# A change to a kernel

A Trainium2 kernel in raw Bass. Each change is traced through the code before it is run; then its result is given, and at the end why.

## The inputs

From the reference program:

~~~python
kernel_name = 'mk_flamingo_gated_d1_seqx_r4_92b591'
~~~

The reference program's inputs, by name, type and shape:

~~~text
x: float32 [8, 100, 1024]
ctx_4096: float32 [8, 361, 1024]
g_xattn: float32 [1]
g_ffn: float32 [1]
L0_ffn_W_gate: float32 [1024, 8]
L0_ffn_b_gate: float32 [8]
L0_ffn_W_e: float32 [8, 1024, 1024]
L0_ffn_b_e: float32 [8, 1024]
~~~

## The kernel

This version passes the check below. Parts that the changes do not touch are left out, as marked.

~~~python
from contextlib import ExitStack
import concourse.bass as bass
from concourse import mybir
F32 = mybir.dt.float32
F32R = mybir.dt.float32r
F16 = mybir.dt.float16
I32 = mybir.dt.int32
ALU = mybir.AluOpType
ACT = mybir.ActivationFunctionType
AX = mybir.AxisListType
P = 128
EPS = 1e-5
TOP_K = 2
STATIC_TILES = 2
FAR = 1000
def gated_block(nc, x, ctx_kv, g_xattn, g_ffn, w_gate, b_gate, w_e, b_e, out):
    B, Q, D = x.shape
    KV = ctx_kv.shape[1]
    E = w_gate.shape[1]
    H = w_e.shape[2]
    KD = D // P
    HB = H // 2
    N_TOK = B * Q
    KV_T = [(a, min(P, KV - a)) for a in range(0, KV, P)]
    LAST = len(KV_T) - 1
    MAX_TILES = -(-N_TOK // P)
    OVER = MAX_TILES - STATIC_TILES
    COLS = E * MAX_TILES
    assert out.shape[0] == N_TOK + P and H == D and E == KD and B % 2 == 0 and E % 2 == 0
    assert N_TOK < FAR
    es = ExitStack()
    with es:
        def sb(name, shape, dt=F32, stack=es):
            return stack.enter_context(nc.sbuf_tensor(name, shape, dt))
        def sem(name):
            return es.enter_context(nc.semaphore(name))
        hn_rows = nc.dram_tensor("hn_rows", [N_TOK + P, D], F32, kind="Internal").ap()
        ident = sb("ident", [P, P])
        before = sb("before", [Q, Q], F16)
        ones = sb("ones", [Q, Q], F16)
# ... lines 41 to 44 left out
        tok_far = sb("tok_far", [Q, B])
        spare_row = sb("spare_row", [P, 1])
        used_shift = sb("used_shift", [P, 1])
        seed_bits = sb("seed_bits", [Q, B + 1], I32)
# ... lines 49 to 51 left out
        gx = sb("gx", [P, 1])
        gf = sb("gf", [P, 1])
        tgx = sb("tgx", [P, 1])
        tgf = sb("tgf", [P, 1])
# ... lines 56 to 61 stand in the diff
        wl = [sb("wl0", [P, KD, H], F32R), None]
        att = ExitStack()
        ctx_t = [sb(f"ctx{p}", [P, len(KV_T), D], stack=att) for p in range(2)]
        ctx_h = sb("ctx_h", [P, len(KV_T), D], F32R, stack=att)
        ctx_l = sb("ctx_l", [P, len(KV_T), D], F32R, stack=att)
        kT = sb("kT", [P, KD, KV], stack=att)
        x_all = sb("x_all", [Q, B, D], stack=att)
        normed = sb("normed", [Q, D], stack=att)
        qT = sb("qT", [P, KD, Q], stack=att)
        probs = sb("probs", [Q, KV], stack=att)
        probsT_h = sb("probsT_h", [P, len(KV_T), Q], F32R, stack=att)
        probsT_l = sb("probsT_l", [P, len(KV_T), Q], F32R, stack=att)
        hnT = sb("hnT", [P, KD, Q], stack=att)
        stats = sb("stats", [Q, B + 1, 2, 6], stack=att)
        mean_var = sb("mean_var", [Q, B + 1, 2], stack=att)
        var_eps = sb("var_eps", [Q, B + 1], stack=att)
        neg_half = sb("neg_half", [Q, B + 1], stack=att)
        half_bits = sb("half_bits", [Q, B + 1], I32, stack=att)
        guess = [sb(f"guess{j}", [Q, B + 1], stack=att) for j in range(NEWTON)]
        guess_sq = sb("guess_sq", [Q, B + 1], stack=att)
        inv_std = sb("inv_std", [Q, B + 1], stack=att)
        shift = sb("shift", [Q, B + 1], stack=att)
# ... lines 84 to 93 left out
        chosen_sum = sb("chosen_sum", [Q, E], F16, stack=att)
        slot_of = sb("slot_of", [Q, E], stack=att)
        picked = sb("picked", [Q, TOP_K, E], stack=att)
        slot_i = sb("slot_i", [Q, TOP_K], I32, stack=att)
        slot_col_i = sb("slot_col_i", [Q, TOP_K], I32, stack=att)
        slot_row_i = sb("slot_row_i", [Q, TOP_K], I32, stack=att)
# ... lines 100 to 103 left out
        slot_acc = sb("slot_acc", [P, COLS], stack=att)
        used = sb("used", [P, COLS], stack=att)
        over_f = sb("over_f", [1, E], stack=att)
        over_i = sb("over_i", [1, E], I32, stack=att)
        over_e = sb("over_e", [1, E], stack=att)
# ... lines 109 to 119 stand in the diff
        xl_over = sb("xl_over", [P, KD, P], F32R)
        bias = sb("bias", [P, H])
        ps = [es.enter_context(nc.psum_tensor(f"ps{j}", [P, 2 * 512], F32)) for j in range(4)]
        turn_bank = [ps[j // 2][:, 512 * (j % 2):512 * (j % 2) + 512] for j in range(4)]
        score_ps = ps[2][0:Q, 0:KV]
        rank_ps = ps[2][0:Q, 368:368 + E]
        count_ps = ps[2][0:Q, 384:384 + E]
        probsT_ps = ps[2][:, 512:512 + len(KV_T) * Q]
# ... lines 128 to 134 stand in the diff
        s_tanh = sem("tanh_ready")
        s_tgf = sem("tgf_half_ready")
        s_zero = sem("spare_rows_zeroed")
        s_x0 = sem("x0_loaded")
# ... lines 139 to 160 left out
        s_h = sem("h_ready")
# ... lines 162 to 164 left out
        s_hnstore = sem("hn_stored")
        s_wh = sem("w_high_ready")
        s_wl = sem("w_low_ready")
        s_wl0 = sem("w_low_ready_first")
        s_wfree = sem("w_used")
# ... lines 170 to 172 left out
        s_sum = sem("chosen_summed")
        s_slot = sem("slot_step")
        s_tok_col = sem("tok_col_ready")
        s_slots_ps = sem("slots_ready")
        s_acc = sem("slots_added")
        s_count = sem("counts_ready")
        s_last = sem("table_step")
# ... lines 180 to 185 stand in the diff
        s_xh = [sem(f"x_high_ready{t}") for t in range(2)]
        s_xl = [sem(f"x_low_ready{t}") for t in range(2)]
        s_mm0 = sem("tile0_multiplied")
        s_yev = [sem(f"y_evacuated{t}") for t in range(2)]
        s_y = sem("y_ready")
        s_added = sem("y_added")
# ... lines 192 to 200 left out
        def wait_apart(eng, semaphore, value):
            if not isinstance(value, int):
                value = eng.to_reg(value)
            eng.wait_ge(s_const, 1)
            eng.wait_ge(semaphore, value)
        def of_batch(tile, b):
# ... lines 207 to 212 stand in the diff
        def stage1(eng, step):
            for s in range(3):
                step(s, s % 2)
            with eng.Fori(1, B // 2 - 1) as i:
                step(2 * i + 1, 1)
                step(2 * i + 2, 0)
            for s in range(B - 1, B + 3):
                step(s, s % 2)
        def parts(s):
            if not isinstance(s, int):
                return True, True, True, True
            return s < B, 1 <= s <= B, 2 <= s <= B + 1, s >= 3
        def stage3(eng, expert):
            expert(0, 0, False)
            expert(1, 1, False)
            with eng.Fori(1, E // 2 - 1) as i:
# ... lines 229 to 234 left out
        def group(s, g):
            if not isinstance(s, int):
                return GROUPS * s - 4 + g
            before_s = sum(NEW * (c < B) + 2 * (2 <= c <= B + 1) for c in range(s))
            return before_s + (g if s < B else g - NEW)
        def group_bank(s, g):
            return turn_bank[(group(s, g) if isinstance(s, int) else g) % 4]
        def evacuated(s, g):
            if not isinstance(s, int):
# ... lines 244 to 247 left out
        def _(sp):
# ... lines 249 to 253 left out
            def load_context(b, p):
                sp.dma_start(ctx_t[p][:, 0:LAST, :],
                             ctx_kv[b, 0:P * LAST, :].rearrange("(a p) d -> p a d", p=P)).then_inc(s_ctx[p], 16)
                first, rows = KV_T[LAST]
                sp.dma_start(ctx_t[p][0:rows, LAST, :], ctx_kv[b, first:KV, :]).then_inc(s_ctx[p], 16)
# ... lines 259 to 263 left out
            first, rows = KV_T[LAST]
            for half, cols in enumerate((slice(0, D // 2), slice(D // 2, D))):
                sp.dma_start(ctx_t[0][:, 0:LAST, cols], ctx_kv[0, 0:first, cols].rearrange("(a p) d -> p a d", p=P)
                             ).then_inc(s_ctx0[half], 16)
                sp.dma_start(ctx_t[0][0:rows, LAST, cols], ctx_kv[0, first:KV, cols]).then_inc(s_ctx0[half], 16)
            sp.dma_start(x_all[:, 1:B, :], x[1:B, :, :].rearrange("b q d -> q b d")).then_inc(s_x, 16)
            load_context(1, 1)
            load_parameters()
            for k in range(KD):
                if k == KD - 1:
                    sp.wait_ge(s_zero, 32)
                load_weights(0, k, s_raw0)
            def step(s, p):
                if isinstance(s, int) and (s == 0 or s > B - 2):
# ... lines 278 to 282 left out
            for k in range(KD):
                sp.wait_ge(s_wl0, k + 1)
                load_weights(1, k, s_raw[k])
            for t in range(2):
                sp.wait_ge(s_gath[t], 16)
            sp.wait_ge(s_table, 1)
# ... lines 289 to 298 left out
                weights_of(2 * i + 1, 1)
            weights_of(E - 2, 0)
            sp.wait_ge(s_yev[1], E - 1)
            load_bias(E - 1)
# ... lines 303 to 308 stand in the diff
                if not isinstance(n, int) or n >= 4:
                    pe.wait_ge(s_evac[g % 2], evacuated(s, g) - 2)
                at = 0
                for rows, src in blocks:
                    mm = nc.tensor.transpose(bank[:, at:at + rows], src, ident[0:rows, 0:rows])
                    at += rows
                mm.then_inc(s_turned, 1)
            def step(s, p):
                has_a, has_b, has_c, has_d = parts(s)
                def turn_context(groups):
                    for g in groups:
                        turn(s, g, [(rows, ctx_t[p][0:rows, a, g * P:(g + 1) * P])
                                    for a, (_, rows) in enumerate(KV_T)])
                if has_a:
                    if isinstance(s, int) and s == 0:
# ... lines 324 to 330 left out
                if has_b:
# ... lines 332 to 334 left out
                    for a, (first, rows) in enumerate(KV_T):
                        mm = nc.tensor.transpose(probsT_ps[0:rows, a * Q:(a + 1) * Q],
                                                 probs[:, first:first + rows], ident[0:Q, 0:Q])
                    mm.then_inc(s_pT, 1)
                if has_d:
                    pe.wait_ge(s_chosen, s - 2)
                    if not isinstance(s, int) or s > 3:
                        pe.wait_ge(s_sum, s - 3)
                    nc.tensor.matmul(rank_ps, before[:, :], chosen[:, :], start=True, stop=False)
                    nc.tensor.matmul(rank_ps, ones[:, :], chosen_sum[:, :], start=False, stop=True).then_inc(s_rank, 1)
# ... lines 345 to 349 left out
                if has_b:
                    after(pe, s_h, s - 1)
                    pe.wait_ge(s_pTl, s)
                    pe.wait_ge(s_cl, s)
                    for n in range(2):
                        cols = slice(n * 512, (n + 1) * 512)
                        for a, (_, rows) in enumerate(KV_T):
                            products = ((probsT_h, ctx_h), (probsT_h, ctx_l), (probsT_l, ctx_h))
                            for c, (weights, values) in enumerate(products):
                                mm = nc.tensor.matmul(att_ps[:, cols], weights[0:rows, a, :], values[0:rows, a, cols],
                                                      start=(a == 0 and c == 0), stop=(a == LAST and c == 2))
                    mm.then_inc(s_att, 1)
                if has_c:
# ... lines 363 to 374 stand in the diff
                for k in range(KD):
                    if has_a:
                        mm = nc.tensor.matmul(score_ps, qT[:, k, :], kT[:, k, :], start=(k == 0), stop=(k == KD - 1))
                        if k == KD - 1:
                            mm.then_inc(s_scores, 1)
                    if has_c and k == 2:
# ... lines 381 to 383 left out
                        if has_d:
                            pe.wait_ge(s_acc, s - 2)
                        for j in range(KD):
# ... lines 387 to 411 stand in the diff
                def turn_over(j):
                    pe.wait_ge(o_gath, 16 * (over_before + j) + 16)
                    turn_rows(over_rows).then_inc(o_xT, 1)
                def multiplover_rows(j):
                    n = over_before + j
                    pe.wait_ge(o_xl, n + 1)
                    pe.wait_ge(o_yev, n + 1)
                    for k in range(KD):
                        mm = multiply(xh_over, xl_over, p, k, over_ps)
# ... lines 421 to 434 stand in the diff
                    mm = multiply(xh[0], xl[0], p, k, y_ps[0])
                mm.then_inc(s_mm0, 1)
                with pe.If(over > 0):
                    multiplover_rows(0)
                    with pe.If(over > 1):
                        with pe.Fori(1, OVER) as j:
                            with pe.If(over > j):
# ... lines 442 to 445 left out
                pe.wait_ge(s_xl[1], e + 1)
                after(pe, s_yev[1], e)
                for k in range(KD):
                    multiply(xh[1], xl[1], p, k, y_ps[1]).then_inc(s_wfree, 1)
# ... lines 450 to 456 stand in the diff
            def normalise(b, column, done_sem):
                nc.scalar.activation(normed[:, :], of_batch(x_all, b), ACT.Identity, bias=shift[:, bass.ds(column, 1)],
                                     scale=inv_std[:, bass.ds(column, 1)]).then_inc(done_sem, 1)
            def split_high(k, dst):
                nc.scalar.activation(at_k(dst, k), at_k(raw, k), ACT.Copy).then_inc(s_wh, 1)
# ... lines 462 to 467 stand in the diff
                nc.scalar.activation(tgf[:, :], gf[:, :], ACT.Tanh).then_inc(s_tanh, 1)
                act.wait_ge(s_tanh, 2)
                nc.scalar.mul(tgf_half[:, :], tgf[:, :], 1.0 / TOP_K).then_inc(s_tgf, 1)
            def step(s, p):
                has_a, has_b, has_c, _ = parts(s)
                if has_a and not (isinstance(s, int) and s == 0):
                    turned(s, 2, kT[:, 2, :], KV)
                if has_a:
                    act.wait_ge(s_xln, 1 if isinstance(s, int) and s == 0 else 2)
                    if not isinstance(s, int) or s >= 3:
                        act.wait_ge(s_turned, group(s - 1, NEW + 1) + 1)
                        act.wait_ge(s_hnstore, 16 * (s - 2))
# ... lines 480 to 482 left out
                    for g in range(0 if isinstance(s, int) and s == 0 else 4, KD - 2, 2):
                        turned(s, g, kT[:, g, :], KV)
                if has_b:
                    act.wait_ge(s_pT, s)
                    rows = KV_T[LAST][1]
                    nc.scalar.activation(probsT_h[:, 0:LAST, :].rearrange("p a q -> p (a q)"),
                                         probsT_ps[:, 0:LAST * Q], ACT.Copy)
                    nc.scalar.activation(probsT_h[0:rows, LAST, :], probsT_ps[0:rows, LAST * Q:(LAST + 1) * Q],
                                         ACT.Copy).then_inc(s_pTh, 1)
# ... lines 492 to 494 left out
                if has_c:
                    act.wait_ge(s_hln, s - 1)
                    if has_a:
                        act.wait_ge(s_turned, group(s, KD + 1) + 1)
                    else:
# ... lines 500 to 505 stand in the diff
                    for a, (_, rows) in enumerate(KV_T):
                        nc.scalar.activation(ctx_h[0:rows, a, :], ctx_t[p][0:rows, a, :], ACT.Copy).then_inc(s_ch, 1)
                if isinstance(s, int) and s == 0:
                    parameters()
                if has_b:
                    act.wait_ge(s_raw0, 16 * KD)
                    split_high(s - 1, wh[0])
                if not isinstance(s, int) or s + 1 < B:
                    turned(s + 1, 0, kT[:, 0, :], KV)
                if has_a:
                    act.wait_ge(s_negmax, s + 1)
                    after(act, s_coef, s)
                    nc.scalar.activation(probs[:, :], score_ps, ACT.Exp, bias=neg_max[:, :],
                                         accum_out=prob_sum[:, :]).then_inc(s_probs, 1)
            stage1(act, step)
# ... lines 521 to 535 stand in the diff
                        act.wait_ge(s_wfree, KD * (e - 2) + k + 1)
                    act.wait_ge(s_raw[k], 16 * e)
                    split_high(k, wh[p])
            def expert(e, p, last):
                over = act.value_load(tile_table[0:1, 0, bass.ds(e, 1)], min_val=0, max_val=OVER)
                over_before = act.value_load(tile_table[0:1, 1, bass.ds(e, 1)], min_val=0, max_val=OVER * E)
                def split_over(j):
                    act.wait_ge(o_xT, over_before + j + 1)
                    split_rows(xh_over).then_inc(o_xh, 1)
                if not last:
                    weights(e + 1, 1 - p, range(0, 2))
                split_tile(e, 1)
                if not last:
                    weights(e + 1, 1 - p, range(2, 5))
                with act.If(over > 0):
                    split_over(0)
                if not last:
                    weights(e + 1, 1 - p, range(5, KD))
                with act.If(over > 1):
                    with act.Fori(1, OVER) as j:
                        with act.If(over > j):
                            act.wait_ge(o_mm, over_before + j)
                            split_over(j)
                    act.nop()
# ... lines 560 to 566 stand in the diff
            def measure(b, column):
                rows = of_batch(x_all, b)
                for half in range(2):
                    last = nc.vector.bn_stats(stats[:, column, half, :], rows[:, half * 512:(half + 1) * 512])
                return last
# ... lines 572 to 580 left out
            def newton(link, j, cols):
                r0 = guess[j][:, cols]
                r1 = guess[j + 1][:, cols] if j + 1 < NEWTON else inv_std[:, cols]
                link(nc.vector.tensor_tensor(guess_sq[:, cols], r0, r0, ALU.mult))
                link(nc.vector.tensor_tensor(guess_sq[:, cols], guess_sq[:, cols], neg_half[:, cols], ALU.mult))
                link(nc.vector.scalar_tensor_tensor(out=r1, in0=guess_sq[:, cols], scalar=1.5, in1=r0,
                                                    op0=ALU.add, op1=ALU.mult))
            def norm_and_choose(call, measured=None, cols=None, chosen_batch=None):
                made = [0]
                link = norm_link(call, made)
                choice = chosen_batch is not None
                if measured is not None:
                    link(measured, True)
                if choice:
                    dve.wait_ge(s_logit_ps, chosen_batch + 1)
                    last = nc.vector.tensor_tensor(logit[:, :], logit_ps, bg[0:Q, :], ALU.add)
                    other = logit[:, :].unsqueeze(1).to_broadcast([Q, E, E])
                    own = logit[:, :].unsqueeze(2).to_broadcast([Q, E, E])
                if cols is not None:
# ... lines 600 to 605 left out
                if cols is not None:
                    last = nc.vector.tensor_scalar(var_eps[:, cols], mean_var[:, cols, 1], EPS, None, ALU.add)
                link(last)
                if choice:
                    last = nc.vector.tensor_tensor(tied[:, :, :], tied[:, :, :], lower_e[:, :, :], ALU.mult)
                if cols is not None:
                    nc.vector.tensor_scalar(neg_half[:, cols], var_eps[:, cols], -0.5, None, ALU.mult)
                    last = nc.vector.tensor_scalar(half_bits[:, cols], var_eps[:, cols].bitcast(I32), 1, -1,
                                                   ALU.logical_shift_right, ALU.bitwise_xor)
                link(last, True)
                if cols is not None:
                    last = nc.vector.tensor_tensor(guess[0][:, cols].bitcast(I32), half_bits[:, cols],
                                                   seed_bits[:, cols], ALU.add)
                if choice:
                    last = nc.vector.tensor_tensor(above[:, :, :], above[:, :, :], tied[:, :, :], ALU.add)
                link(last)
                if choice:
                    last = nc.vector.tensor_reduce(place[:, :], above[:, :, :], AX.X, ALU.add)
                if cols is not None:
# ... lines 625 to 627 left out
                if choice:
                    nc.vector.tensor_scalar(chosen[:, :], place[:, :], float(TOP_K), None, ALU.is_lt).then_inc(s_chosen, 1)
                    nc.vector.tensor_tensor(onehot[:, :, :], place[:, :].unsqueeze(1).to_broadcast([Q, TOP_K, E]),
                                            choice_no[:, :, :], ALU.is_equal).then_inc(s_chosen_own, 1)
                if cols is not None:
                    for j in range(1, NEWTON - 1):
                        newton(link, j, cols)
                    assert made[0] == NORM_STEPS - 3
            def finish_norm(call, cols, ready):
                newton(norm_link(call, [NORM_STEPS - 3]), NEWTON - 1, cols)
                nc.vector.scalar_tensor_tensor(out=shift[:, cols], in0=mean_var[:, cols, 0], scalar=-1.0,
                                               in1=inv_std[:, cols], op0=ALU.mult, op1=ALU.mult).then_inc(ready, 1)
            def locate(b):
# ... lines 641 to 647 left out
                link(nc.vector.tensor_tensor(slot_of[:, :], rank_ps, expert_base[:, :], ALU.add))
                dve.wait_ge(s_chosen_own, b + 1)
                link(nc.vector.tensor_tensor(picked[:, :, :], slot_of[:, :].unsqueeze(1).to_broadcast([Q, TOP_K, E]),
                                             onehot[:, :, :], ALU.mult))
                with nc.allow_low_precision(reason="whole numbers below 2**13"):
                    link(nc.vector.tensor_reduce(slot_i[:, :], picked[:, :, :], AX.X, ALU.add))
# ... lines 654 to 657 left out
                assert made[0] == SLOT_STEPS
                for c in range(TOP_K):
                    nc.vector.tensor_scalar(at_row[:, c, :], iota_slot[:, :], slot_row[:, c:c + 1], None, ALU.is_equal)
                    last = nc.vector.tensor_scalar(tok_col[:, c, :], iota_col[:, :], slot_col[:, c:c + 1],
                                                   tok_far[:, bass.ds(b, 1)], ALU.is_equal, ALU.mult)
                last.then_inc(s_tok_col, 1)
                nc.vector.tensor_tensor(chosen_sum[:, :], chosen_sum[:, :], chosen[:, :], ALU.add).then_inc(s_sum, 1)
            def add_slots(b):
# ... lines 666 to 671 stand in the diff
            dve.wait_ge(s_const, 1)
            dve.wait_ge(s_x0, 16)
            norm_and_choose(0, measure(0, 0), slice(0, 1))
            finish_norm(0, slice(0, 1), s_xln)
# ... lines 676 to 681 stand in the diff
                if has_a:
                    for g in range(1, KD - 4, 2):
                        turned(s, g, kT[:, g, :], KV)
                if isinstance(s, int) and s == 1:
                    cols = slice(x_early.start, x_early.stop)
                    norm_and_choose(1, x_measured[0], cols)
                    finish_norm(1, cols, s_xln)
                elif not isinstance(s, int) or 2 <= s <= B + 1:
                    if has_d:
                        wait_apart(dve, s_hn, s - 2)
                    finish_norm(s, columns(s - 1), s_hln)
                if has_a:
                    turned(s, KD - 3, kT[:, KD - 3, :], KV)
                if has_b:
                    dve.wait_ge(s_pTh, s)
                    rows = KV_T[LAST][1]
                    nc.vector.tensor_tensor(probsT_l[:, 0:LAST, :].rearrange("p a q -> p (a q)"), probsT_ps[:, 0:LAST * Q],
                                            probsT_h[:, 0:LAST, :].rearrange("p a q -> p (a q)"), ALU.subtract)
                    nc.vector.tensor_tensor(probsT_l[0:rows, LAST, :], probsT_ps[0:rows, LAST * Q:(LAST + 1) * Q],
                                            probsT_h[0:rows, LAST, :], ALU.subtract).then_inc(s_pTl, 1)
# ... lines 702 to 704 left out
                if has_b:
# ... lines 706 to 709 left out
                    nc.vector.tensor_tensor(coef[:, :], inv_sum[:, :], tgx[0:Q, :], ALU.mult).then_inc(s_coef, 1)
                if isinstance(s, int) and s == 0:
                    dve.wait_ge(s_x, 16)
                    for b in x_early:
                        x_measured[0] = measure(b, b)
                if isinstance(s, int) and s == 1:
                    for b in x_late:
                        measure(b, b)
                if has_d:
                    locate(s - 3)
                if has_b:
                    dve.wait_ge(s_coef, s)
                    dve.wait_ge(s_att, s)
# ... lines 723 to 735 stand in the diff
                    dve.wait_ge(s_scores, s + 1)
                    after(dve, s_probs, s)
                    nc.vector.tensor_reduce(neg_max[:, :], score_ps, AX.X, ALU.max, negate=True).then_inc(s_negmax, 1)
            def split_low(e, k, p):
                dve.wait_ge(s_wh, KD * (e + 1) + k + 1)
                nc.vector.tensor_tensor(at_k(wl[p], k), at_k(raw, k), at_k(wh[p], k), ALU.subtract).then_inc(s_wl, 1)
# ... lines 742 to 747 left out
            dve.wait_ge(s_acc, B)
            link(nc.vector.tensor_scalar(used[:, :], slot_acc[:, :], 0.0, used_shift[:, 0:1], ALU.is_lt, ALU.mult))
            nc.vector.scalar_tensor_tensor(out=slot_token[:, :], in0=slot_acc[:, :], scalar=spare_row[:, 0:1],
                                           in1=used[:, :], op0=ALU.add, op1=ALU.add).then_inc(s_slot_token, 1)
            dve.wait_ge(s_count, 1)
            link(nc.vector.tensor_scalar(over_f[:, :], count_ps[0:1, :], float(-STATIC_TILES * P + P - 1), 0.0,
                                         ALU.add, ALU.max))
# ... lines 755 to 757 left out
            link(nc.vector.tensor_tensor(over_m[:, :, :], lower_e[0:1, :, :],
                                         over_e[:, :].unsqueeze(1).to_broadcast([1, E, E]), ALU.mult))
            link(nc.vector.tensor_reduce(over_b[:, :], over_m[:, :, :], AX.X, ALU.add))
            nc.vector.tensor_copy(tile_table[:, 1, :], over_b[:, :]).then_inc(s_table, 1)
            dve.wait_ge(s_hstore, 16 * B)
# ... lines 763 to 774 stand in the diff
            def finish(banks, dst, evacuated_sem, n, ready):
                nc.vector.tensor_tensor(dst[:, :], banks[:, :], bias[:, :], ALU.add).then_inc(evacuated_sem, 1)
                dve.wait_ge(evacuated_sem, n)
                nc.vector.tensor_scalar(dst[:, :], dst[:, :], 0.0, tgf_half[:, 0:1], ALU.max, ALU.mult
                                        ).then_inc(ready, 1)
            def evacuate(e, t):
                if t == 0:
                    dve.wait_ge(s_mm0, e + 1)
                else:
                    dve.wait_ge(s_wfree, KD * e + KD)
                dve.wait_ge(s_bias, 16 * e + 16)
                if not (isinstance(e, int) and e == 0 and t == 0):
                    dve.wait_ge(s_added, 16 * (2 * e + t))
                finish(y_ps[t], y, s_yev[t], e + 1, s_y)
            def expert(e, p, last):
                over = dve.value_load(tile_table[0:1, 0, bass.ds(e, 1)], min_val=0, max_val=OVER)
                over_before = dve.value_load(tile_table[0:1, 1, bass.ds(e, 1)], min_val=0, max_val=OVER * E)
                def split_over(j):
                    dve.wait_ge(o_xh, over_before + j + 1)
                    split_rows(xl_over, xh_over).then_inc(o_xl, 1)
                def evacuate_over(j):
                    n = over_before + j
                    dve.wait_ge(o_mm, n + 1)
                    finish(over_ps, over_rows, o_yev, n + 2, o_y)
                if not last:
                    weights(e + 1, 1 - p, range(0, 2))
                split_tile(e, 1)
                if not last:
                    weights(e + 1, 1 - p, range(2, 5))
                with dve.If(over > 0):
                    split_over(0)
                evacuate(e, 0)
                if not last:
                    weights(e + 1, 1 - p, range(5, KD))
                with dve.If(over > 0):
                    evacuate_over(0)
                    with dve.If(over > 1):
                        with dve.Fori(1, OVER) as j:
                            with dve.If(over > j):
                                split_over(j)
                                evacuate_over(j)
                        dve.nop()
                    dve.nop()
# ... lines 818 to 824 stand in the diff
            made = [0]
            def link(ins):
                made[0] += 1
# ... lines 828 to 830 left out
            link(g.memset(ident[:, :], 0.0))
# ... lines 832 to 834 left out
            link(g.iota(seed_bits[:, :], [[0, B + 1]], base=SEED_BITS, channel_multiplier=0))
            link(g.memset(ones[:, :], 1.0))
            link(g.memset(chosen_sum[:, :], 0.0))
            link(g.memset(slot_acc[:, :], 0.0))
# ... lines 839 to 842 left out
            link(g.iota(expert_base[:, :], [[MAX_TILES * P, E]], base=0, channel_multiplier=0,
                        allow_small_or_imprecise_dtypes=True))
            link(g.iota(tok_far[:, :], [[Q, B]], base=-FAR, channel_multiplier=1, allow_small_or_imprecise_dtypes=True))
            link(g.iota(spare_row[:, :], [[0, 1]], base=N_TOK, channel_multiplier=1, allow_small_or_imprecise_dtypes=True))
            link(g.iota(used_shift[:, :], [[0, 1]], base=FAR - N_TOK, channel_multiplier=-1,
                        allow_small_or_imprecise_dtypes=True))
            pool.wait_ge(s_const0, made[0])
            link(g.affine_select(out=ident[:, :], in_=ident[:, :], compare_op=ALU.not_equal, fill=1.0, base=0,
# ... lines 851 to 853 left out
            link(g.affine_select(out=lower_e[:, :, :], in_=lower_e[:, :, :], compare_op=ALU.is_gt, fill=0.0, base=0,
                                 pattern=[[1, E], [-1, E]], channel_multiplier=0))
            pool.wait_ge(s_const0, made[0])
# ... lines 857 to 862 stand in the diff
                    wait_apart(pool, s_hn, s - 1)
                    g.dma_start(hn_rows[bass.ds((s - 2) * Q, Q), :], normed[:, :]).then_inc(s_hnstore, 16)
# ... lines 865 to 870 stand in the diff
                        last = g.tensor_tensor(ctx_l[0:rows, a, :], ctx_t[p][0:rows, a, :], ctx_h[0:rows, a, :],
                                               ALU.subtract)
                    last.then_inc(s_cl, 1)
                if has_b:
                    pool.wait_ge(s_wh, s)
                    g.tensor_tensor(at_k(wl[0], s - 1), at_k(raw, s - 1), at_k(wh[0], s - 1),
                                    ALU.subtract).then_inc(s_wl0, 1)
            stage1(pool, step)
            pool.wait_ge(s_slot_token, 1)
# ... lines 880 to 896 stand in the diff
            def add_tile(e, t, p):
                pool.wait_ge(s_y, 2 * e + t + 1)
                if not (isinstance(e, int) and e == 0 and t == 0):
                    wait_apart(pool, s_added, 16 * (2 * e + t))
                add_rows(y, idx_now[:, 2 * p + t:2 * p + t + 1], s_added)
            def expert(e, p, last):
                over = pool.value_load(tile_table[0:1, 0, bass.ds(e, 1)], min_val=0, max_val=OVER)
                over_before = pool.value_load(tile_table[0:1, 1, bass.ds(e, 1)], min_val=0, max_val=OVER * E)
                idx = idx_now[:, 2 * STATIC_TILES:2 * STATIC_TILES + 1]
                def gather_over(j):
                    g.tensor_copy(idx, slot_token[:, bass.ds(e * MAX_TILES + STATIC_TILES + j, 1)]).then_inc(o_idx, 1)
                    wait_apart(pool, o_idx, over_before + j + 1)
                    gather(over_rows, idx, o_gath)
                def add_over(j):
                    n = over_before + j
                    wait_apart(pool, o_y, n + 1)
                    add_rows(over_rows, idx, o_added)
                    wait_apart(pool, o_added, 16 * n + 16)
                with pool.If(over > 0):
                    gather_over(0)
                if not last:
                    gather_tile(e + 1, 0, 1 - p)
                    gather_tile(e + 1, 1, 1 - p)
                add_tile(e, 0, p)
                with pool.If(over > 0):
                    wait_apart(pool, s_added, 32 * e + 16)
                    add_over(0)
                    with pool.If(over > 1):
                        with pool.Fori(1, OVER) as j:
                            with pool.If(over > j):
                                gather_over(j)
                                add_over(j)
# ... lines 929 to 935 stand in the diff
            pool.wait_ge(s_added, 16 * 2 * E)
NEWTON = 3
SEED_BITS = 0x5F3759DF + 1
NORM_STEPS = 5 + 3 * NEWTON
SLOT_STEPS = 5
_INS = ["x", "ctx_4096", "g_xattn", "g_ffn", "L0_ffn_W_gate", "L0_ffn_b_gate", "L0_ffn_W_e", "L0_ffn_b_e"]
def kernel(**inputs):
# ... lines 943 to 947 left out
    for name in _INS:
        a = np.ascontiguousarray(inputs[name])
        arrays[f"in_{name}"] = a
        args.append(nc.dram_tensor(f"in_{name}", a.shape, mybir.dt.from_np(a.dtype), kind="ExternalInput").ap())
# ... lines 952 to 956 left out
~~~

## The check

Each version is built for the chip and then run in the instruction-level simulator with its race detector on. The run must end, and the outputs must be finite and agree with the reference within bounds. A version can fail by a data race, a semaphore race, a deadlock, NaN or inf, wrong values, a read of memory that it has not written, or a refusal by the build. The simulator fills memory that was never written with NaN and refuses most reads of bytes that still belong to an earlier tile. The race detector takes semaphore waits and drains, with what follows from them, as order. Queue order serves between TensorE's matmuls and transposes, except in the row-tile case below; on another engine it does not order a compute instruction's write after an earlier compute instruction's read, whatever the distance. It also counts as data races, when nothing orders them, two engines on one PSUM bank and 32-partition quadrant, reads included; two matmuls from different row tiles of one tiling mode into one bank and quadrant; and two Pool instructions in which different Q7 cores both read or both write the same 16 partitions, the cores being counted from each operand's start partition. A wait on an engine's compute instruction covers its earlier compute instructions. Most reads of SBUF or PSUM bytes last written under another tensor's name are refused, padding included.

## Change 1, to the kernel above

~~~diff
--- before.py
+++ after.py
@@ -56,6 +56,8 @@
         tgf_half = sb("tgf_half", [P, 1])
         tile_table = sb("tile_table", [1, 2, E], I32)
         slot_token = sb("slot_token", [P, COLS], I32)
+        early_flag = sb("early_flag", [1, 1], I32)
+        early_token = sb("early_token", [P, 1], I32)
         idx_now = sb("idx_now", [P, 2 * STATIC_TILES + 1], I32)
         raw = sb("raw", [P, KD, H])
         wh = [sb("wh0", [P, KD, H], F32R), None]
@@ -109,11 +111,16 @@
         over_m = sb("over_m", [1, E, E], stack=att)
         over_b = sb("over_b", [1, E], stack=att)
         att.close()
+        xg, xh, xl = [], [], []
+        xg.append(sb("xg0", [P, D]))
+        xh.append(sb("xh0", [P, KD, P], F32R))
+        xl.append(sb("xl0", [P, KD, P], F32R))
+        assert 3 * D <= len(KV_T) * D
         wh[1] = sb("wh1", [P, KD, H], F32R)
         wl[1] = sb("wl1", [P, KD, H], F32R)
-        xg = [sb(f"xg{t}", [P, D]) for t in range(2)]
-        xh = [sb(f"xh{t}", [P, KD, P], F32R) for t in range(2)]
-        xl = [sb(f"xl{t}", [P, KD, P], F32R) for t in range(2)]
+        xg.append(sb("xg1", [P, D]))
+        xh.append(sb("xh1", [P, KD, P], F32R))
+        xl.append(sb("xl1", [P, KD, P], F32R))
         y = sb("y", [P, H])
         over_rows = sb("over_rows", [P, D])
         xh_over = sb("xh_over", [P, KD, P], F32R)
@@ -128,7 +135,8 @@
         logit_ps = ps[2][0:Q, 840:840 + E]
         slot_ps = ps[2][:, 864:864 + COLS]
         att_ps = ps[3][0:Q, 0:D]
-        xT_ps, over_ps, *y_ps = ps
+        xT_ps, over_ps = ps[0], ps[1]
+        y_ps = (ps[3], ps[2])
         s_params = sem("params_loaded")
         s_const0 = sem("const_filled")
         s_const = sem("const_ready")
@@ -180,6 +188,9 @@
         s_table = sem("tile_table_ready")
         s_slot_token = sem("slot_token_ready")
         s_bias = sem("bias_loaded")
+        s_early_count = sem("early_count_ready")
+        s_early_step = sem("early_step")
+        s_early = sem("early_flag_ready")
         s_idx = sem("idx_staged")
         s_gath = [sem(f"gathered{t}") for t in range(2)]
         s_xT = [sem(f"x_turned{t}") for t in range(2)]
@@ -207,6 +218,10 @@
             return tile[:, bass.ds(b, 1), :].rearrange("q a n -> q (a n)")
         def at_k(tile, k):
             return tile[:, bass.ds(k, 1), :].rearrange("p a n -> p (a n)")
+        EARLY_K = 3
+        def load_early(eng):
+            eng.wait_ge(s_early, 1)
+            return eng.value_load(early_flag[0:1, 0:1], min_val=0, max_val=1)
         def after(eng, semaphore, value):
             if not (isinstance(value, int) and value == 0):
                 eng.wait_ge(semaphore, value)
@@ -303,6 +318,29 @@
         @block.tensor
         def _(pe):
             pe.wait_ge(s_const, 1)
+            early = []
+            def turn_rows(rows):
+                for k in range(KD):
+                    mm = nc.tensor.transpose(xT_ps[:, k * P:(k + 1) * P], rows[:, k * P:(k + 1) * P], ident[:, :])
+                return mm
+            def turn_tile(e, t):
+                pe.wait_ge(s_gath[t], 16 * e + 16)
+                turn_rows(xg[t]).then_inc(s_xT[t], 1)
+            def multiply(high, low, p, k, into):
+                products = ((high, wh[p]), (high, wl[p]), (low, wh[p]))
+                for c, (rows, weights) in enumerate(products):
+                    for n in range(2):
+                        mm = nc.tensor.matmul(into[:, n * HB:(n + 1) * HB], rows[:, k, :],
+                                              weights[:, k, n * HB:(n + 1) * HB],
+                                              start=(k == 0 and c == 0), stop=(k == KD - 1 and c == 2))
+                return mm
+            def multiply_early(ks):
+                with pe.If(early[0] > 0):
+                    pe.wait_ge(s_xl[0], 1)
+                    pe.wait_ge(s_h, B)
+                    for k in ks:
+                        pe.wait_ge(s_wl0, k + 1)
+                        multiply(xh[0], xl[0], 0, k, y_ps[0])
             def turn(s, g, blocks):
                 bank = group_bank(s, g)
                 n = group(s, g)
@@ -363,12 +401,17 @@
                     pe.wait_ge(s_hn, s - 1)
                     for g in range(2):
                         turn(s, NEW + g, [(Q, normed[:, k * P:(k + 1) * P]) for k in range(4 * g, 4 * g + 4)])
+                if isinstance(s, int) and s == B + 2:
+                    multiply_early(range(1, EARLY_K))
                 if has_d:
                     pe.wait_ge(s_tok_col, s - 2)
                     for c in range(TOP_K):
                         mm = nc.tensor.matmul(slot_ps, at_row[:, c, :], tok_col[:, c, :], start=(c == 0),
                                               stop=(c == TOP_K - 1))
                     mm.then_inc(s_slots_ps, 1)
+                if isinstance(s, int) and s == B:
+                    pe.wait_ge(s_sum, B - 2)
+                    nc.tensor.matmul(count_ps, ones[:, :], chosen_sum[:, :], start=True, stop=True).then_inc(s_early_count, 1)
                 if has_a:
                     pe.wait_ge(s_evac[0], evacuated(s, KD))
                     pe.wait_ge(s_evac[1], evacuated(s, KD + 1))
@@ -387,25 +430,16 @@
                             mm = nc.tensor.matmul(logit_ps, hnT[:, j, :], wg[:, j, :], start=(j == 0),
                                                   stop=(j == KD - 1))
                         mm.then_inc(s_logit_ps, 1)
+                if isinstance(s, int) and s == B:
+                    early.append(load_early(pe))
+                    with pe.If(early[0] > 0):
+                        turn_tile(0, 0)
+                if isinstance(s, int) and s == B + 1:
+                    multiply_early(range(0, 1))
             stage1(pe, step)
             pe.wait_ge(s_sum, B)
             pe.wait_ge(s_acc, B)
             nc.tensor.matmul(count_ps, ones[:, :], chosen_sum[:, :], start=True, stop=True).then_inc(s_count, 1)
-            def turn_rows(rows):
-                for k in range(KD):
-                    mm = nc.tensor.transpose(xT_ps[:, k * P:(k + 1) * P], rows[:, k * P:(k + 1) * P], ident[:, :])
-                return mm
-            def turn_tile(e, t):
-                pe.wait_ge(s_gath[t], 16 * e + 16)
-                turn_rows(xg[t]).then_inc(s_xT[t], 1)
-            def multiply(high, low, p, k, into):
-                products = ((high, wh[p]), (high, wl[p]), (low, wh[p]))
-                for c, (rows, weights) in enumerate(products):
-                    for n in range(2):
-                        mm = nc.tensor.matmul(into[:, n * HB:(n + 1) * HB], rows[:, k, :],
-                                              weights[:, k, n * HB:(n + 1) * HB],
-                                              start=(k == 0 and c == 0), stop=(k == KD - 1 and c == 2))
-                return mm
             def expert(e, p, last):
                 over = pe.value_load(tile_table[0:1, 0, bass.ds(e, 1)], min_val=0, max_val=OVER)
                 over_before = pe.value_load(tile_table[0:1, 1, bass.ds(e, 1)], min_val=0, max_val=OVER * E)
@@ -421,14 +455,20 @@
                     mm.then_inc(o_mm, 1)
                 pe.wait_ge(s_xl[0], e + 1)
                 after(pe, s_yev[0], e)
+                first = isinstance(e, int) and e == 0
                 for k in range(KD):
-                    if k == 1:
+                    if k == (5 if first else 1):
                         turn_tile(e, 1)
-                    if k == 5:
+                    if k == (7 if first else 5):
                         with pe.If(over > 0):
                             wait_apart(pe, s_xl[1], e + 1)
                             turn_over(0)
-                    if isinstance(e, int) and e == 0:
+                    if first and k < EARLY_K:
+                        with pe.If(early[0] < 1):
+                            pe.wait_ge(s_wl0, k + 1)
+                            multiply(xh[0], xl[0], p, k, y_ps[0])
+                        continue
+                    if first:
                         pe.wait_ge(s_wl0, k + 1)
                     else:
                         pe.wait_ge(s_wl, KD * (e - 1) + k + 1)
@@ -450,7 +490,8 @@
                     if k == KD // 2 and not last:
                         turn_tile(e + 1, 0)
             pe.wait_ge(s_table, 1)
-            turn_tile(0, 0)
+            with pe.If(early[0] < 1):
+                turn_tile(0, 0)
             stage3(pe, expert)
         @block.scalar
         def _(act):
@@ -462,6 +503,16 @@
             def turned(s, g, dst, cols):
                 act.wait_ge(s_turned, group(s, g) + 1)
                 nc.scalar.activation(dst, group_bank(s, g)[:, 0:cols], ACT.Copy).then_inc(s_evac[0], 1)
+            def split_rows(high):
+                return nc.scalar.activation(high[:, :, :].rearrange("p k m -> p (k m)"), xT_ps[:, :], ACT.Copy)
+            def split_tile(e, t):
+                act.wait_ge(s_xT[t], e + 1)
+                if t == 0:
+                    after(act, s_mm0, e)
+                else:
+                    after(act, s_wfree, KD * e)
+                split_rows(xh[t]).then_inc(s_xh[t], 1)
+            early = []
             def parameters():
                 act.wait_ge(s_params, 64)
                 nc.scalar.activation(tgx[:, :], gx[:, :], ACT.Tanh).then_inc(s_tanh, 1)
@@ -500,6 +551,10 @@
                         act.wait_ge(s_turned, group(s - 1, NEW + 1) + 1)
                         act.wait_ge(s_hnstore, 16 * (s - 2))
                     normalise(s - 2, B, s_hn)
+                    if isinstance(s, int) and s == B + 1:
+                        early.append(load_early(act))
+                        with act.If(early[0] > 0):
+                            split_tile(0, 0)
                     turned(s, NEW, hnT[:, 0:4, :].rearrange("p k q -> p (k q)"), 4 * Q)
                 if has_a:
                     after(act, s_att, s)
@@ -521,15 +576,6 @@
             act.wait_ge(s_slot_token, 1)
             act.wait_ge(s_hstore, 16 * B)
             act.wait_ge(s_hnstore, 16 * B)
-            def split_rows(high):
-                return nc.scalar.activation(high[:, :, :].rearrange("p k m -> p (k m)"), xT_ps[:, :], ACT.Copy)
-            def split_tile(e, t):
-                act.wait_ge(s_xT[t], e + 1)
-                if t == 0:
-                    after(act, s_mm0, e)
-                else:
-                    after(act, s_wfree, KD * e)
-                split_rows(xh[t]).then_inc(s_xh[t], 1)
             def weights(e, p, ks):
                 for k in ks:
                     if not (isinstance(e, int) and e == 1):
@@ -560,7 +606,8 @@
                 if not last:
                     split_tile(e + 1, 0)
             act.wait_ge(s_table, 1)
-            split_tile(0, 0)
+            with act.If(early[0] < 1):
+                split_tile(0, 0)
             stage3(act, expert)
         @block.vector
         def _(dve):
@@ -666,6 +713,16 @@
                 dve.wait_ge(s_slots_ps, b + 1)
                 after(dve, s_acc, b)
                 nc.vector.tensor_tensor(slot_acc[:, :], slot_acc[:, :], slot_ps, ALU.add).then_inc(s_acc, 1)
+            def start_early():
+                dve.wait_ge(s_acc, B - 2)
+                nc.vector.tensor_scalar(used[:, 0:1], slot_acc[:, 0:1], 0.0, used_shift[:, 0:1], ALU.is_lt,
+                                        ALU.mult).then_inc(s_early_step, 1)
+                dve.wait_ge(s_early_step, 1)
+                nc.vector.scalar_tensor_tensor(out=early_token[:, :], in0=slot_acc[:, 0:1], scalar=spare_row[:, 0:1],
+                                               in1=used[:, 0:1], op0=ALU.add, op1=ALU.add)
+                dve.wait_ge(s_early_count, 1)
+                nc.vector.tensor_scalar(early_flag[:, :], count_ps[0:1, 0:1], float(P), None, ALU.is_ge
+                                        ).then_inc(s_early, 1)
             def turned(s, g, dst, cols):
                 dve.wait_ge(s_turned, group(s, g) + 1)
                 nc.vector.tensor_copy(dst, group_bank(s, g)[:, 0:cols]).then_inc(s_evac[1], 1)
@@ -676,6 +733,13 @@
             x_early, x_late = range(1, B - 3), range(B - 3, B)
             def columns(s):
                 return slice(x_late.start if isinstance(s, int) and s == 1 else B, B + 1)
+            def split_rows(low, high):
+                return nc.vector.tensor_tensor(low[:, :, :].rearrange("p k m -> p (k m)"), xT_ps[:, :],
+                                               high[:, :, :].rearrange("p k m -> p (k m)"), ALU.subtract)
+            def split_tile(e, t):
+                dve.wait_ge(s_xh[t], e + 1)
+                split_rows(xl[t], xh[t]).then_inc(s_xl[t], 1)
+            early = []
             x_measured = [None]
             def step(s, p):
                 has_a, has_b, has_c, has_d = parts(s)
@@ -723,13 +787,20 @@
                     rows = of_batch(x_all, s - 1)
                     nc.vector.scalar_tensor_tensor(out=rows, in0=att_ps, scalar=coef[:, 0:1], in1=rows,
                                                    op0=ALU.mult, op1=ALU.add).then_inc(s_h, 1)
+                if isinstance(s, int) and s == B + 1:
+                    early.append(load_early(dve))
+                    with dve.If(early[0] > 0):
+                        split_tile(0, 0)
                 if has_c:
                     turned(s, NEW + 1, hnT[:, 4:8, :].rearrange("p k q -> p (k q)"), 4 * Q)
                 if has_d:
                     add_slots(s - 3)
                 if has_b:
                     wait_apart(dve, s_h, s)
-                    norm_and_choose(s + 1, measure(s - 1, B), columns(s), s - 2 if has_c else None)
+                    measured = measure(s - 1, B)
+                    if isinstance(s, int) and s == B:
+                        start_early()
+                    norm_and_choose(s + 1, measured, columns(s), s - 2 if has_c else None)
                 elif has_c:
                     norm_and_choose(s + 1, chosen_batch=s - 2)
                 if has_a:
@@ -763,12 +834,6 @@
             dve.wait_ge(s_hnstore, 16 * B)
             dve.wait_ge(s_tgf, 1)
             dve.nop().then_inc(o_yev, 1)
-            def split_rows(low, high):
-                return nc.vector.tensor_tensor(low[:, :, :].rearrange("p k m -> p (k m)"), xT_ps[:, :],
-                                               high[:, :, :].rearrange("p k m -> p (k m)"), ALU.subtract)
-            def split_tile(e, t):
-                dve.wait_ge(s_xh[t], e + 1)
-                split_rows(xl[t], xh[t]).then_inc(s_xl[t], 1)
             def weights(e, p, ks):
                 for k in ks:
                     split_low(e - 1, k, p)
@@ -818,7 +883,8 @@
                 if not last:
                     split_tile(e + 1, 0)
                 evacuate(e, 1)
-            split_tile(0, 0)
+            with dve.If(early[0] < 1):
+                split_tile(0, 0)
             stage3(dve, expert)
         @block.gpsimd
         def _(pool):
@@ -857,6 +923,20 @@
             pool.nop().then_inc(s_const, 1)
             for rows in (out, hn_rows):
                 g.dma_start(rows[N_TOK:N_TOK + P, :], raw[:, KD - 1, :]).then_inc(s_zero, 16)
+            def gather(dst, idx, done_sem):
+                g.indirect_dma_start(dst[:, :], None, hn_rows, bass.IndirectOffsetOnAxis(idx, 0)).then_inc(done_sem, 16)
+            def gather_tile(e, t, p, tokens=None):
+                idx = idx_now[:, 2 * p + t:2 * p + t + 1]
+                if not (isinstance(e, int) and e == 0):
+                    pool.wait_ge(s_xT[t], e)
+                if not (isinstance(e, int) and e < 2):
+                    pool.wait_ge(s_added, 32 * (e - 2) + 16 * t + 16)
+                if tokens is None:
+                    tokens = slot_token[:, bass.ds(e * MAX_TILES + t, 1)]
+                g.tensor_copy(idx, tokens).then_inc(s_idx, 1)
+                wait_apart(pool, s_idx, 2 * e + t + 1)
+                gather(xg[t], idx, s_gath[t])
+            early = []
             def step(s, p):
                 has_a, has_b, has_c, _ = parts(s)
                 if has_c:
@@ -865,6 +945,12 @@
                 if has_b:
                     wait_apart(pool, s_h, s)
                     g.dma_start(out[bass.ds((s - 1) * Q, Q), :], of_batch(x_all, s - 1)).then_inc(s_hstore, 16)
+                if isinstance(s, int) and s == B:
+                    early.append(load_early(pool))
+                    with pool.If(early[0] > 0):
+                        pool.wait_ge(s_zero, 32)
+                        pool.wait_ge(s_hnstore, 16 * (B - 1))
+                        gather_tile(0, 0, 0, early_token[:, :])
                 if has_a:
                     for a, (_, rows) in enumerate(KV_T):
                         pool.wait_ge(s_ch, 3 * s + a + 1)
@@ -880,17 +966,6 @@
             pool.wait_ge(s_zero, 32)
             pool.wait_ge(s_hstore, 16 * B)
             pool.wait_ge(s_hnstore, 16 * B)
-            def gather(dst, idx, done_sem):
-                g.indirect_dma_start(dst[:, :], None, hn_rows, bass.IndirectOffsetOnAxis(idx, 0)).then_inc(done_sem, 16)
-            def gather_tile(e, t, p):
-                idx = idx_now[:, 2 * p + t:2 * p + t + 1]
-                if not (isinstance(e, int) and e == 0):
-                    pool.wait_ge(s_xT[t], e)
-                if not (isinstance(e, int) and e < 2):
-                    pool.wait_ge(s_added, 32 * (e - 2) + 16 * t + 16)
-                g.tensor_copy(idx, slot_token[:, bass.ds(e * MAX_TILES + t, 1)]).then_inc(s_idx, 1)
-                wait_apart(pool, s_idx, 2 * e + t + 1)
-                gather(xg[t], idx, s_gath[t])
             def add_rows(rows, idx, added):
                 g.indirect_dma_start(out, bass.IndirectOffsetOnAxis(idx, 0), rows[:, :], None,
                                      compute_op=ALU.add).then_inc(added, 16)
@@ -929,7 +1004,8 @@
                         pool.nop()
                     pool.nop()
                 add_tile(e, 1, p)
-            gather_tile(0, 0, 0)
+            with pool.If(early[0] < 1):
+                gather_tile(0, 0, 0)
             gather_tile(0, 1, 0)
             pool.wait_ge(s_table, 1)
             stage3(pool, expert)
~~~

### Trace

1. The diff in order.
- SBUF: adds `early_flag` and `early_token`. `xg0`, `xh0`, `xl0` become the first allocations after `att.close()`, ahead of `wh1`, `wl1`. The set of buffers is otherwise the same.
- PSUM: `y_ps` goes from (ps[2], ps[3]) to (ps[3], ps[2]). `xT_ps`=ps[0] and `over_ps`=ps[1] stay.
- Semaphores: `s_early_count`, `s_early_step`, `s_early`. Helper `load_early`, with `EARLY_K`=3.
- PE: helpers move up. At s=B an extra `count_ps` matmul, the flag load and a conditional `turn_tile(0, 0)`. Early k=0 at B+1 and k=1,2 at B+2. In expert 0, k<3 runs only if not early, and the turns move to k=5 and k=7.
- ACT and DVE: conditional `split_tile(0, 0)` at B+1. DVE also runs `start_early` at s=B.
- Pool: conditional gather at s=B. The post-stage gather, turn and splits are guarded by `early[0] < 1`.

2. Names and space. `early_flag` takes 4 bytes and `early_token` 4 bytes per partition, small growth. `early_token` is written by DVE before `early_flag`, whose increment is `s_early`. Every reader goes through `load_early`, which waits `s_early` 1. A wait on an instruction covers its earlier ones, so both are written before use.

3. Which bytes does xg0 take? `ctx_t[0]` is the first tensor of the `att` stack, with len(KV_T)*D words. xg0, xh0 and xl0 take D words each, and the assert `3 * D <= len(KV_T) * D` keeps them inside ctx0. B is even, so ctx0 is last used at s=B-2, and s=B-1 uses ctx1.

4. Is the gather's write to xg0 ordered after every ctx0 access? Pool at s=B has passed `wait_apart(pool, s_h, s)` with B. DVE's `s_h` follows `dve.wait_ge(s_att, s)`, and PE's attention matmul follows `pe.wait_ge(s_cl, s)`. That covers PE's transposes and Pool's own subtractions. ACT's copies were waited through `s_ch`. xh0 and xl0 are written only after `s_xT[0]`, later in the same chain. Ordered on every engine, same-engine write-after-read included.

5. Names on read: xg0 is filled whole by the gather, xh0 whole by ACT, xl0 whole by DVE, before PE reads them. No stale bytes of ctx0 are read.

6. The moved large buffers: wh1 and wl1 now lie lower, xg1, xh1, xl1 about where the group ended. Their writers still wait `s_slot_token`, `s_hstore` 16*B and `s_hnstore` 16*B (ACT, Pool), or the stores plus DVE's own chain of linked waits. The total before `y` is unchanged.

7. PSUM ps[0]: groups before s=B number 10B+2(B-2)=12B-4, taking NEW=10, KD=8. With B even this is 0 mod 4, so step B's two groups use banks 0 and 1, exactly `xT_ps`. Can `turn_tile(0, 0)` overwrite them unread? It follows the logit matmuls, which read `hnT`, and both hnT halves come from those evacuations. The waits stand in left-out lines 381 to 383. Step B+1's groups are 12B-2 and 12B-1, banks 2 and 3 = ps[1], clear of ACT's and DVE's reading of ps[0]. Step B+2 has no groups.

8. PSUM ps[3]: early products accumulate over `att_ps`. PE waits `s_h` B, and DVE's last read of `att_ps` carries that increment. k=0 starts, k=1,2 add, expert 0 continues at k=3. Matmuls between go to ps[2] and ps[0] or ps[1], so no other start clears bits in ps[3].

9. `count_ps` at s=B: start=True clears bits of ps[2] bank 0 only. `rank_ps` is complete and DVE's read precedes `s_sum` B-2, which PE waits. ACT's last score read precedes `s_probs`, needed before PE transposed probs. The next PE write to that bank is rank at B+1, after PE's `s_early` wait, so DVE's read is finished. slot and logit lie in bank 1 (columns 840 and up). PE's read of `chosen_sum` is ordered before the B+1 update by `dve.wait_ge(s_early_count, 1)`.

10. ps[2] as y tile 1: written only after PE's `s_table` wait, behind DVE's final count read. The swap makes no conflict.

11. DVE's write-after-read on `used` and `slot_acc`: the early token op reads both. `add_slots(B-2)` and the final `used` write come after DVE's own `load_early` at B+1, which waits on an instruction later than the reader. The read-after-writes have `s_acc` B-2 and `s_early_step` 1.

12. Values: after batches 0..B-3, count of expert 0 at least 128 means slots 0..127 of column 0 are filled for good, since later batches take higher ranks. Token = tok-FAR + N_TOK+p + FAR-N_TOK-p = tok. So early and final indices agree, and a count below 128 leaves the old path.

13. Cycle at s=B? `start_early` needs `s_acc` B-2 (DVE itself, earlier in the step) and `s_early_count` (PE, needs `s_sum` B-2 from locate(B-3), earlier). PE's logit comes before `load_early`, and DVE's choice comes after `start_early`. Pool waits `s_early`, then `s_hnstore` 16*(B-1), which are exactly the stores issued (batches 0..B-2). PE then waits the gather. No cycle.

14. Cycle at B+1? ACT's normalise precedes its split, PE's turns need `s_hn` and earlier `s_evac` counts, ACT waits `s_xT[0]` from step B, DVE waits `s_xh[0]`, PE's early multiply waits `s_xl[0]` after logits. `s_wl0` comes from Pool steps 1..B. It runs on.

15. Expert 0: turn of tile 1 at k=5 overwrites ps[0] after `s_xl[0]` 1, so both splits are done. ACT and DVE prepare expert-1 weights for k=0,1 without needing PE. At k=7 `s_xl[1]` follows from the k=5 turn. `mm` is defined by k=3..7 in either branch. Each of `s_gath[0]`, `s_xT[0]`, `s_xh[0]`, `s_xl[0]` gets its first increment once, on all engines from one flag.

16. DRAM: the early gather reads `hn_rows` rows of batches 0..B-3, whose stores were waited. At B+1 Pool stores rows of batch B-1, behind `s_hn` B. Does anything order that store after the gather? ACT's normalise waits `s_turned` of step B's groups, before the turn that uses the gather; nothing else printed does. By issue alone there is no order, as the Trainium skill's "DMA: Bandwidth & Descriptors" says for two DMAs. The rows differ, though: every early index is below (B-2)*Q and the store begins at (B-1)*Q, so the bytes touched are disjoint. A detector that counts the gather's whole source operand would object; the check speaks of the same memory.

17. Weighing: no printed access shares bytes without order. The riskiest new access is the early gather, both for its write into ctx0 (closed by `wait_apart(pool, s_h, s)`) and for its read of `hn_rows` beside the later store (closed by disjoint rows). The second is the remaining doubt, and would appear as a data race if the flag is taken. The forecast is a pass.

Verdict before the run: it passes the check (chance of passing: 66 in 100).

### Result

The version failed with a data race.

~~~text
RaceCondition: Single-core race (core 0)
READ(tile_table) without proper synchronization with prior op WRITE(tile_table) which is DVE instruction #465, but this READ is only synchronized with DVE instructions through #464.
Prior Instruction I-4723 : DVE TensorCopy wait:S[table_step]>=7 out=[dt.int32@tile_table_set+8:[[16, 1], [1, 8]]] in=[dt.float32@over_b_set:[[8, 1], [1, 8]]]  update:S[tile_table_ready]++1
Current Instruction I-4744 : DVE TensorLoad out=[R[DVE_tmp_load_tile_table_4743]] in=[dt.int32@tile_table_set+8:[[16, 1], [1, 1]]] 
~~~

## Trying a fix

The message says that DVE's load of `tile_table` at offset 8, the `over_before` of expert 0, is synchronised with DVE only through #464, while the `tensor_copy` that increments `s_table` is #465. DVE never waits `s_table` itself. Before the change, `split_tile(0, 0)` waited `s_xh[0]`, which ACT raised only after its own `s_table` wait, and so carried #465. Now that wait sits in `with dve.If(early[0] < 1):`; on the early path it was met in step B+1, before the table existed, so nothing orders #465. A repair must order the table write before `stage3` on both paths. PE, ACT, Pool and SP already wait `s_table`; DVE alone lacks it. One wait ahead of the guard serves both paths and also restores order after the read of `over_b` for later writes over that space.

~~~diff
--- before.py
+++ after.py
@@ -884,4 +884,5 @@
                     split_tile(e + 1, 0)
                 evacuate(e, 1)
+            dve.wait_ge(s_table, 1)
             with dve.If(early[0] < 1):
                 split_tile(0, 0)
~~~

The new wait names the increment that DVE #465 itself makes, earlier in DVE's queue, so it cannot deadlock, and it covers every earlier DVE instruction before the first expert load. `s_table` has a single increment, so no count shifts and no space is added. The remaining risk is another order that the unguarded split used to carry, or a later fault in the moved expert 0 turns; the other engines' own `s_table` waits make that less likely. Chance of passing: 85 in 100.

The patched version passed the check.

The run confirms that the added wait removes the race and that the check finds no second fault; no chip ran the patched version. It is a cure: the wait orders the table write before the loads with the flag set. With the flag clear, the guarded split's `dve.wait_ge(s_xh[t], e + 1)`, for tile 0, already gave that order, so it adds nothing there. The try was wrong that the wait restores order after the read of `over_b`: DVE's printed later writes into the reused space already follow ACT's or PE's own wait for `s_table`, through `s_wh`, `s_xh[1]` or `s_mm0`, so that order was not lost. The early gather, turn, splits and products all stay, and no printed line needs the same repair.

## Why change 1 failed

DVE's queue order does not order a register load after an earlier write; the message and the check apply that rule within one engine. Before the change the protection was indirect: `split_tile(0, 0)` stood without a condition, and its wait led back through ACT to `act.wait_ge(s_table, 1)`. The message does not print the flag, but with it clear the guarded split would still have given the order.

The Trainium skill's VectorE page also says that a same-engine read-after-write is unsafe without a semaphore, and its PSUM page says that the sequencer waits only for dispatch. On a chip, `dve.value_load` could therefore return a stale `over_before`, which sets the values of the overflow waits; that harm was not run.

The trace in hindsight. Step 1 noted that the DVE split became guarded, but no step listed the wait lost with it. Step 6 came nearest with "or the stores plus DVE's own chain of linked waits": the last `tile_table` write is a bare `tensor_copy`, not passed to `link`. Step 14 followed `s_xh[0]` only for a cycle, and step 15 only for the count of increments. Asking what remains before `dve.value_load` when the flag is 1 would have shown the race. Step 17's "no printed access shares bytes without order" is thus false.

Step 6 also errs in saying that `wh1` and `wl1` "now lie lower": they were the first allocations after `att.close()` and now follow `xg0`, `xh0` and `xl0`, so they move up by 3*D words. This played no part in the race.

Step 16's doubt was the gather's declared source, the whole of `hn_rows`. The patched version keeps that source and passed. As the race could arise only with the flag set, the early gather ran, so the check does not refuse the wide source beside the later store, unless a left-out line orders the two.

To carry over. When a change puts a call under a condition or moves it earlier, follow each wait inside it back through the other engines, and recheck every later access that relied on it, same-engine reads such as register loads of a table included.
